# A change to a kernel

A Trainium2 kernel in Tile for eight cores. Each change is traced through the code before it is run; then its result is given, and at the end why.

## The inputs

From the reference program:

~~~python
kernel_name = 'mk_macaron_d1_jaxref_r4_a535d3'
~~~

The reference program's inputs, by name, type and shape, before any split over the cores:

~~~text
L0_attn_x: bfloat16 [1, 4096, 256]
L0_attn_WQ: bfloat16 [16, 16, 256]
L0_attn_WK: bfloat16 [16, 16, 256]
L0_attn_WV: bfloat16 [16, 16, 256]
L0_attn_WO: bfloat16 [16, 256, 16]
L0_ffn_W_exp: bfloat16 [256, 1024]
L0_ffn_b_exp: bfloat16 [1024]
L0_ffn_up_weights: bfloat16 [10, 512, 2, 2]
L0_ffn_up_bias: bfloat16 [1024]
L0_ffn_down_weights: bfloat16 [10, 512, 2, 2]
L0_ffn_W_con: bfloat16 [1024, 256]
L0_ffn_b_con: bfloat16 [256]
L0_ffn_down_bias: bfloat16 [256]
~~~

## The kernel

This version passes the check below.

~~~python
import numpy as np
import ml_dtypes
from concourse import mybir
import concourse.bass as bass
BF = mybir.dt.bfloat16
F32 = mybir.dt.float32
AF = mybir.ActivationFunctionType
ALU = mybir.AluOpType
SAFE = 57600.0
GROUP = [list(range(8))]
ALL8 = ("core_a", "core_b", "hbm")
EPS = 1e-5
def input_shard_spec():
    return {
        "L0_ffn_W_exp": (None, ALL8),
        "L0_ffn_b_exp": (ALL8,),
        "L0_ffn_up_bias": (ALL8,),
    }
def _bf(a):
    return np.ascontiguousarray(a).astype(ml_dtypes.bfloat16)
def _tables():
    p = np.arange(64)
    i = np.arange(128)
    rep = np.zeros((64, 14, 128), np.float32)
    for k in range(7):
        for ik in range(2):
            rep[:, 2 * k + ik, :] = ((p[:, None] >> k) == (i[None, :] >> (k + 1))) & (((i[None, :] >> k) & 1) == ik)
    msk = np.zeros((64, 128), np.float32)
    off = 0
    for k in range(7):
        s = 1 << k
        msk[:, off:off + s] = (p[:, None] & (s - 1)) == np.arange(s)[None, :]
        off += s
    fold = np.concatenate([rep.reshape(64, -1), msk], axis=1)
    ident = np.eye(128, dtype=np.float32)
    hmask = ((i[:, None] // 16) == np.arange(8)[None, :]).astype(np.float32)
    gen = np.concatenate([ident, hmask], axis=1)
    r = np.arange(128)
    causal = np.zeros((8, 128, 16), np.float32)
    sel = np.zeros((8, 128, 8), np.float32)
    for c in range(8):
        causal[c] = r[:, None] <= (16 * c + np.arange(16))[None, :]
        sel[c, :, c] = 1.0
    core = np.concatenate([causal, sel], axis=2)
    e16 = np.zeros((16, 8, 128), np.float32)
    for b in range(8):
        e16[b, b, :] = 1.0
        e16[8 + b, b, :] = 1.0
    past = np.zeros((8, 128, 8, 128), np.float32)
    p8, u16 = r // 16, r % 16
    for c in range(8):
        for t in range(8):
            past[c, :, t, :] = np.where((t < p8)[:, None] | ((t == p8)[:, None] & (r[None, :] <= (16 * c + u16)[:, None])), 0.0, -1e30)
    return _bf(fold), _bf(gen), _bf(core), _bf(e16.reshape(16, 1024)), _bf(past.reshape(8, 128, 1024))
def _zero_fill(eng, ap):
    eng.memset(ap, 0.0)
def kernel(tc, ins, outs):
    nc = tc.nc
    v, s, g, pe = nc.vector, nc.scalar, nc.gpsimd, nc.tensor
    ET = mybir.EngineType
    x = ins["L0_attn_x"]
    out = outs[0]
    t_fold, t_gen, t_core, t_e16, t_past = _tables()
    d_past = nc.inline_tensor(t_past, name="c_past")
    d_fold = nc.inline_tensor(t_fold, name="c_fold")
    d_gen = nc.inline_tensor(t_gen, name="c_gen")
    d_core = nc.inline_tensor(t_core, name="c_core")
    d_e16 = nc.inline_tensor(t_e16, name="c_esel")
    pid = nc.partition_id()
    with (
        tc.sbuf_pool(name="w", bufs=1) as wp,
        tc.sbuf_pool(name="a", bufs=2) as ap,
        tc.psum_pool(name="ps", bufs=2) as pp,
    ):
        def big():
            return pp.tile([128, 1536], F32, name="psS", tag="S", bufs=2)
        def misc(dt=F32, tag="m"):
            return pp.tile([128, 512 if dt == F32 else 1024], dt, name="psM", tag=tag, bufs=1)
        def bcast(dst, src, pat="R p f -> S p R f", **kw):
            return (dst, src, pat, kw)
        def gather(*items):
            with tc.collective(replica_groups=GROUP, shared_outs=[d[:] for d, _, _, _ in items], sems=len(items)) as cc:
                incs = [cc.remote_dma_broadcast_einops(d[:], sr, remote_sem=r, repeat=pat, **kw)
                        for r, (d, sr, pat, kw) in zip(cc.sems, items)]
                for r, inc, (d, _, _, _) in zip(cc.sems, incs, items):
                    cc.wait_inc(r, inc, acquire=[d[:]])
        wlo = wp.tile([64, 2, 7, 4], BF, name="wlo")
        for ud, nm in enumerate(("up", "down")):
            srcv = ins[f"L0_ffn_{nm}_weights"][0:7].rearrange("k (c p) a b -> c p k (a b)", c=8)
            nc.sync.dma_start(out=wlo[:, ud, :, :], in_=srcv[bass.ds(pid, 1)].rearrange("o p k e -> (o p) k e"))
        fold = wp.tile([64, 15 * 128], BF, name="fold", tag="r3")
        s.dma_start(out=fold[:], in_=d_fold[:, :])
        gen = wp.tile([128, 136], BF, name="gen")
        g.dma_start(out=gen[:], in_=d_gen[:, :])
        ident = gen[:, 0:128]
        hmask = gen[:, 128:136]
        wexp = wp.tile([128, 2, 128], BF, name="wexp")
        s.dma_start(out=wexp[:], in_=ins["L0_ffn_W_exp"][:, :].rearrange("(h p) i -> p h i", p=128))
        wexpT = wp.tile([128, 258], BF, name="wexpT")
        g.dma_start(out=wexpT[:, 256:257], in_=ins["L0_ffn_b_exp"][:].unsqueeze(1))
        whi = wp.tile([128, 2, 12, 4], BF, name="whi")
        for ud, nm in enumerate(("up", "down")):
            srcv = ins[f"L0_ffn_{nm}_weights"][7:10].rearrange("k (n p) a b -> p (k n) (a b)", p=128)
            g.dma_start(out=whi[:, ud, :, :], in_=srcv)
        core = wp.tile([128, 24], BF, name="core")
        nc.sync.dma_start(out=core[:], in_=d_core[bass.ds(pid, 1)].rearrange("o p f -> (o p) f"))
        causal = core[:, 0:16]
        sel = core[:, 16:24]
        xt = wp.tile([128, 4, 256], BF, name="xt")
        xv = x[0].rearrange("(i t c u) d -> i t c u d", i=4, t=8, c=8, u=16)
        for i in range(4):
            nc.sync.dma_start(out=xt[:, i, :], in_=xv[i, :, bass.ds(pid, 1), :, :])
        wcon = wp.tile([128, 8, 256], BF, name="wcon", tag="r0")
        g.dma_start(out=wcon[:], in_=ins["L0_ffn_W_con"][:, :].rearrange("(b p) n -> p b n", p=128))
        ub = wp.tile([128, 1], BF, name="ub")
        g.dma_start(out=ub[:], in_=ins["L0_ffn_up_bias"][:].unsqueeze(1))
        wqkv = wp.tile([128, 3, 2, 256], BF, name="wqkv", tag="r4")
        for j, nm in enumerate(("WQ", "WK", "WV")):
            nc.sync.dma_start(out=wqkv[:, j, :, :], in_=ins[f"L0_attn_{nm}"].rearrange("h k d -> (h k) d").rearrange("(m p) d -> p m d", p=128))
        brow = wp.tile([2, 256], BF, name="brow")
        nc.sync.dma_start(out=brow[0:1, :], in_=ins["L0_ffn_b_con"][:].unsqueeze(0))
        nc.sync.dma_start(out=brow[1:2, :], in_=ins["L0_ffn_down_bias"][:].unsqueeze(0))
        esel = wp.tile([16, 1024], BF, name="esel")
        nc.sync.dma_start(out=esel[:], in_=d_e16[:, :])
        won = wp.tile([128, 2, 16, 16], BF, name="won", tag="r6")
        for m in range(2):
            nc.sync.dma_start(out=won[:, m, :, :], in_=ins["L0_attn_WO"][:, 128 * m:128 * (m + 1), :].rearrange("h p v -> p h v"))
        wup = wp.tile([128, 8, 260], BF, name="wup")
        wdn = wp.tile([128, 8, 256], BF, name="wdn")
        bias16 = wp.tile([16, 128], BF, name="bias16")
        ones8 = wp.tile([8, 128], BF, name="ones8")
        ones2 = ones8[0:2, :]
        sq = [wp.tile([128, 4, 128], BF, name=f"sq{i}") for i in range(4)]
        nm = wp.tile([8, 4, 4], F32, name="nm")
        flag = wp.tile([128, 1], mybir.dt.int32, name="flag")
        expo = wp.tile([128, 4], F32, name="expo")
        hmf = wp.tile([128, 8], F32, name="hmf")
        wT = wp.tile([128, 3, 2, 256], BF, name="wT")
        woT = wp.tile([128, 2, 256], BF, name="woT")
        pdg = [wp.tile([128, 16, 128], BF, name=f"pdg{t}") for t in range(8)]
        x1 = [wp.tile([128, 256], F32, name=f"x1_{i}") for i in range(4)]
        x2 = [wp.tile([128, 256], F32, name=f"x2_{i}") for i in range(4)]
        qm = [wp.tile([128, 2, 8, 128], BF, name=f"qm{i}") for i in range(4)]
        kraw = [wp.tile([128, 8, 256], BF, name=f"kraw{i}") for i in range(4)]
        kall = [wp.tile([128, 2, 8, 128], BF, name=f"kall{i}") for i in range(4)]
        vall = [wp.tile([128, 8, 272], BF, name=f"vall{i}") for i in range(4)]
        xnT1 = [wp.tile([128, 2, 128], BF, name=f"xnT1_{i}") for i in range(4)]
        gT1 = [wp.tile([128, 8, 128], BF, name=f"gT1_{i}") for i in range(4)]
        vl = [wp.tile([128, 16, 17], BF, name=f"vl{i}") for i in range(2)]
        def stats(src, mv):
            st = ap.tile([128, 6], F32, name="st", tag="st")
            v.bn_stats(st[:], src)
            v.bn_aggr(mv, st[:])
        def rstd_of(var, n):
            rs = ap.tile([128, n], F32, name="rs", tag="rs")
            ve = ap.tile([128, n], F32, name="ve", tag="ve")
            v.tensor_scalar(ve[:], var, EPS, None, op0=ALU.add)
            g.tensor_tensor(rs[:], ve[:], expo[:, 0:n], op=ALU.pow)
            return rs
        def norm(src, mean, rs):
            xn = ap.tile([128, 256], BF, name="xn", tag="xn")
            v.tensor_scalar(xn[:], src, mean, rs, op0=ALU.subtract, op1=ALU.mult)
            return xn
        def transp(xn, p):
            for h in range(2):
                pe.transpose(p[:, 128 * h:128 * (h + 1)], xn[:, 128 * h:128 * (h + 1)], ident)
        def two(p):
            return p[:, 0:256].rearrange("p (a b) -> p a b", a=2)
        def up_bank(xnT, ph, q, b0, b1, bias=True):
            for b in range(b0, b1):
                for h in range(2):
                    pe.matmul(ph[:, 128 * b:128 * (b + 1)], lhsT=wup[:, 4 * q + b, 128 * h:128 * (h + 1)], rhs=xnT[:, h, :],
                              start=(b == 0 and h == 0), stop=(not bias and b == 3 and h == 1), skip_group_check=True)
            if b1 == 4 and bias:
                pe.matmul(ph[:, 0:512], lhsT=bias16[:], rhs=esel[:, 512 * q:512 * (q + 1)], start=False, stop=True, skip_group_check=True)
        def down(gT, py, b0=0, b1=8):
            if b0 == 0:
                pe.matmul(py, lhsT=ones2, rhs=brow[:], start=True, stop=False)
            for b in range(b0, b1):
                pe.matmul(py, lhsT=gT[:, b, :], rhs=wdn[:, b, :], start=False, stop=(b == 7))
        wsrc = wp.tile([128, 128], BF, name="wsrc")
        def warm(ps, n):
            for _ in range(n):
                pe.matmul(ps[:, 1024:1152], lhsT=wsrc[:], rhs=wsrc[:], start=True, stop=True, skip_group_check=True)
        with tc.manual_schedule(engines={ET.PE, ET.Activation, ET.DVE, ET.Pool}):
            v.memset(wsrc[:], 1.0)
            idle = big()
            warm(idle, 30)
            s.preload_act_table(AF.Gelu)
            v.memset(ones8[:], 1.0)
            v.memset(expo[:], -0.5)
            for k in range(2):
                v.memset(vl[k][:, :, 16:17], 1.0)
            yT = wp.tile([128, 258], BF, name="yT")
            v.memset(yT[:, 257:258], 0.0)
            wul = wp.tile([128, 260], BF, name="wul")
            v.memset(wul[:, 258:260], 0.0)
            v.tensor_copy(hmf[:], hmask)
            pt = misc(BF)
            for h in range(2):
                pe.transpose(pt[:, 128 * h:128 * (h + 1)], wexp[:, h, :], ident)
            s.copy(wexpT[:, 0:256], pt[:, 0:256])
            mlo = [wp.tile([128, 128], BF, name=f"mlo{u}") for u in range(2)]
            mch = [wp.tile([128, 128], F32, name=f"mch{u}") for u in range(2)]
            mbase = 15 * 128 - 128
            def lowmat(u, fps, between=None):
                off = 0
                offs = []
                for k in range(7):
                    S = 1 << k
                    xk = wp.tile([64, S, 4], BF, name=f"xk{u}{k}")
                    v.tensor_tensor(xk[:], fold[:, mbase + S - 1:mbase + 2 * S - 1].unsqueeze(2).broadcast_to([64, S, 4]),
                                    wlo[:, u, k, :].unsqueeze(1).broadcast_to([64, S, 4]), op=ALU.mult)
                    xf = xk[:].rearrange("p b (e i) -> p (b e) i", i=2)
                    for ik in range(2):
                        pe.matmul(fps[:, off:off + 2 * S], lhsT=fold[:, (2 * k + ik) * 128:(2 * k + ik + 1) * 128],
                                  rhs=xf[:, :, ik], start=(ik == 0), stop=(ik == 1))
                    if k < 5:
                        warm(idle, 1)
                    offs.append(off)
                    off += 2 * S
                if between:
                    between()
                cur, nxt = mch
                v.tensor_copy(cur[:, 0:2], fps[:, 0:2])
                for k in range(1, 7):
                    S = 1 << k
                    f = fps[:, offs[k]:offs[k] + 2 * S].rearrange("p (l e) -> p e l", e=2)
                    dst = (mlo[u] if k == 6 else nxt)[:, 0:2 * S].rearrange("p (e l) -> p e l", e=2)
                    v.tensor_tensor(dst, f, cur[:, 0:S].unsqueeze(1).broadcast_to([128, 2, S]), op=ALU.mult)
                    cur, nxt = nxt, cur
            lowmat(0, misc(tag="acc"))
            warm(idle, 24)
            h7 = whi[:, :, 0:4, :].rearrange("p u n (e i) -> p u n e i", e=2)
            h8 = whi[:, :, 4:8, :].rearrange("p u n (e i) -> p u n e i", e=2)
            h9 = whi[:, :, 8:12, :].rearrange("p u n (e i) -> p u n e i", e=2)
            chi = wp.tile([128, 2, 8, 8], F32, name="chi")
            c78 = wp.tile([128, 2, 8, 4], F32, name="c78")
            def chipath(u):
                for i9 in range(2):
                    for i8 in range(2):
                        c0 = 2 * i8 + 4 * i9
                        o = c78[:, u, c0:c0 + 2, :].rearrange("p i (b a) -> p i b a", b=2)
                        w7 = h7[:, u, i8 + 2 * i9, :, :].rearrange("p a i -> p i a").unsqueeze(2).broadcast_to([128, 2, 2, 2])
                        w8 = h8[:, u, 2 * i9:2 * i9 + 2, :, i8].rearrange("p a b -> p b a").unsqueeze(1).broadcast_to([128, 2, 2, 2])
                        g.tensor_tensor(o, w7, w8, op=ALU.mult)
                for i9 in range(2):
                    for j9 in range(2):
                        o = chi[:, u, 4 * i9:4 * i9 + 4, 4 * j9:4 * j9 + 4]
                        w9 = h9[:, u, :, j9, i9].unsqueeze(1).broadcast_to([128, 4, 4])
                        g.tensor_tensor(o, c78[:, u, 4 * i9:4 * i9 + 4, :], w9, op=ALU.mult)
            tmpc = wp.tile([128, 2, 8, 8], F32, name="tmpc")
            cown = wp.tile([128, 2, 8], F32, name="cown")
            selu = sel.unsqueeze(1).broadcast_to([128, 8, 8])
            def own(u):
                src = chi[:, u, :, :] if u == 0 else chi[:, u, :, :].rearrange("p a b -> p b a")
                v.tensor_tensor(tmpc[:, u, :, :], src, selu, op=ALU.mult)
                v.tensor_reduce(cown[:, u, :], tmpc[:, u, :, :], axis=mybir.AxisListType.X, op=ALU.add)
            chipath(0)
            for t in range(1, 5):
                _zero_fill(g, pdg[t][:, :, 0:16 * t])
            py = misc()
            pe.matmul(py[:, 0:257], lhsT=mlo[0][:], rhs=wexpT[:, 0:257], start=True, stop=True)
            warm(idle, 16)
            mv1 = wp.tile([128, 4, 2], F32, name="mv1")
            stats(xt[:, 0, :], mv1[:, 0, :])
            v.tensor_copy(yT[:, 0:257], py[:, 0:257])
            yall = wp.tile([128, 8, 258], BF, name="yall", tag="r1")
            gather(bcast(yall, yT[:]))
            own(0)
            diag = wp.tile([128, 8, 128], BF, name="diag", tag="r5")
            for c in range(8):
                s.activation(diag[:, c, :], ident, AF.Copy, scale=cown[:, 0, c:c + 1])
            chipath(1)
            _zero_fill(g, pdg[5][:, :, 0:80])
            lowmat(1, misc(tag="acc"), lambda: (stats(xt[:, 1, :], mv1[:, 1, :]), stats(xt[:, 2, :], mv1[:, 2, :])))
            warm(idle, 36)
            own(1)
            stats(xt[:, 3, :], mv1[:, 3, :])
            rs1 = rstd_of(mv1[:, :, 1], 4)
            pu = misc(tag="acc")
            pbi = misc()
            for c in range(8):
                pe.matmul(pbi[:, 0:1], lhsT=diag[:, c, :], rhs=yall[:, c, 256:257], start=(c == 0), stop=(c == 7))
            for h in range(2):
                for c in range(8):
                    pe.matmul(pu[:, 128 * h:128 * (h + 1)], lhsT=yall[:, c, 128 * h:128 * (h + 1)], rhs=diag[:, c, :], start=(c == 0), stop=(c == 7))
            bsum = wp.tile([128, 1], F32, name="bsum")
            v.tensor_tensor(bsum[:], pbi[:, 0:1], ub[:], op=ALU.add)
            v.tensor_copy(wul[:, 256:257], bsum[:])
            v.tensor_tensor(wul[:, 257:258], bsum[:], wul[:, 256:257], op=ALU.subtract)
            s.copy(wul[:, 0:256], pu[:, 0:256])
            gather(bcast(wup, wul[:]))
            pln = pp.tile([128, 3072], BF, name="psL", tag="S", bufs=2)
            def ln1_norm(i0):
                return [norm(xt[:, i, :], mv1[:, i, 0:1], rs1[:, i:i + 1]) for i in range(i0, i0 + 2)]
            def ln1_T(i0, xs):
                for i, xn in enumerate(xs):
                    for h in range(2):
                        o = 256 * (i0 + i) + 128 * h
                        pe.transpose(pln[:, o:o + 128], xn[:, 128 * h:128 * (h + 1)], ident)
            def ln1_copy(i0):
                for i in range(i0, i0 + 2):
                    v.tensor_copy(xnT1[i][:], pln[:, 256 * i:256 * (i + 1)].rearrange("p (a b) -> p a b", a=2))
            xs = ln1_norm(0)
            pd = misc(BF)
            pe.transpose(pd[:, 0:128], mlo[1][:], ident)
            mdT = wp.tile([128, 128], BF, name="mdT")
            v.tensor_copy(mdT[:], pd[:, 0:128])
            ln1_T(0, xs)
            warm(idle, 6)
            mdl = wp.tile([128, 8, 128], BF, name="mdl")
            for c in range(8):
                if c % 2:
                    s.activation(mdl[:, c, :], mdT[:], AF.Copy, scale=cown[:, 1, c:c + 1])
                else:
                    v.tensor_scalar(mdl[:, c, :], mdT[:], cown[:, 1, c:c + 1], None, op0=ALU.mult)
            pw = misc(tag="acc")
            for c in range(8):
                pe.matmul(pw[:, 0:256], lhsT=mdl[:, c, :], rhs=wcon[:, c, :], start=(c == 0), stop=(c == 7))
            wdl = wp.tile([128, 256], BF, name="wdl")
            s.copy(wdl[:], pw[:, 0:256])
            gather(bcast(wdn, wdl[:]))
            ln1_copy(0)
            xs = ln1_norm(2)
            ln1_T(2, xs)
            warm(idle, 8)
            bcol = wp.tile([128, 2, 8], BF, name="bcol")
            v.tensor_copy(bcol[:], wup[:, :, 256:258].rearrange("p b e -> p e b"))
            for t in range(6, 8):
                _zero_fill(g, pdg[t][:, :, 0:16 * t])
            def wtrans(j, tag):
                pq = misc(BF, tag=tag)
                for dh in range(2):
                    for m in range(2):
                        pe.transpose(pq[:, 256 * dh + 128 * m:256 * dh + 128 * (m + 1)], wqkv[:, j, m, 128 * dh:128 * (dh + 1)], ident)
                s.copy(wT[:, j, :, :], pq[:, 0:512].rearrange("p (a b) -> p a b", a=2))
            ln1_copy(2)
            bfull = wp.tile([128, 8], F32, name="bfull")
            v.tensor_tensor(bfull[:], wup[:, :, 256], wup[:, :, 257], op=ALU.add)
            def up_gelu(i):
                ph = big()
                for q in range(2):
                    up_bank(xnT1[i], ph[:, 512 * q:512 * (q + 1)], q, 0, 4)
                    yield
                s.activation(gT1[i][:], ph[:, 0:1024].rearrange("p (a b) -> p a b", a=8), AF.Gelu)
                yield
            pb = misc(BF)
            pe.transpose(pb[0:16, 0:128], bcol[:].rearrange("p e b -> p (e b)"), ident)
            v.tensor_copy(bias16[:], pb[0:16, 0:128])
            ug = [up_gelu(i) for i in range(4)]
            for _ in range(3):
                next(ug[0])
            wtrans(1, "acc")
            def qkv(i, tags=("m", "m")):
                py = misc(tag=tags[0])
                down(gT1[i], py[:, 0:256], 0, 3)
                yield
                down(gT1[i], py[:, 0:256], 3, 6)
                yield
                down(gT1[i], py[:, 0:256], 6, 8)
                v.scalar_tensor_tensor(x1[i][:], py[:, 0:256], 0.5, xt[:, i, :], op0=ALU.mult, op1=ALU.add)
                mv = ap.tile([128, 2], F32, name="mv", tag="mv")
                stats(x1[i][:], mv[:])
                rs = rstd_of(mv[:, 1:2], 1)
                xn = norm(x1[i][:], mv[:, 0:1], rs[:, 0:1])
                for _ in range(4 if i == 1 else 3):
                    yield
                p = misc(BF, tag=tags[1])
                transp(xn, p)
                xnT = ap.tile([128, 2, 128], BF, name="xnT2", tag="xnT2")
                v.tensor_copy(xnT[:], two(p))
                yield
                keep = []
                def squares():
                    g.tensor_tensor(sq[i][:, 0:2, :], keep[0][:], keep[0][:], op=ALU.mult)
                    g.tensor_tensor(sq[i][:, 2:4, :], kl[:].rearrange("p (a b) -> p a b", a=2), kl[:].rearrange("p (a b) -> p a b", a=2), op=ALU.mult)
                def qpart():
                    pq = misc(tag=tags[0])
                    for m in range(2):
                        for h in range(2):
                            pe.matmul(pq[:, 128 * m:128 * (m + 1)], lhsT=wT[:, 0, h, 128 * m:128 * (m + 1)], rhs=xnT[:, h, :], start=(h == 0), stop=(h == 1))
                    ql = ap.tile([128, 2, 128], BF, name="ql", tag="ql")
                    v.tensor_copy(ql[:], two(pq))
                    keep.append(ql)
                    for h in range(8):
                        (g if i == 0 and h > 5 else v).tensor_scalar(qm[i][:, :, h, :], ql[:], hmf[:, h:h + 1], None, op0=ALU.mult)
                if i > 0:
                    qpart()
                    yield
                kl = ap.tile([128, 256], BF, name="kl", tag="kl")
                pk = misc(tag=tags[0])
                for m in range(2):
                    for h in range(2):
                        pe.matmul(pk[:, 128 * m:128 * (m + 1)], lhsT=wT[:, 1, h, 128 * m:128 * (m + 1)], rhs=xnT[:, h, :], start=(h == 0), stop=(h == 1))
                v.tensor_copy(kl[:], pk[:, 0:256])
                yield
                pv = misc(tag=tags[1])
                for h in range(2):
                    pe.matmul(pv[:, 0:256], lhsT=xnT[:, h, :], rhs=wT[:, 2, h, :], start=(h == 0), stop=(h == 1))
                vli = vl[i % 2]
                (s.copy if i == 0 else v.tensor_copy)(vli[:, :, 0:16], pv[:, 0:256].rearrange("p (a b) -> p a b", a=16))
                gather(bcast(kraw[i], kl[:]),
                       bcast(vall[i], vli[:].rearrange("p a b -> p (a b)"), "R (t u) f -> S (R u) t f", sizes=dict(t=8, u=16)))
                if i > 0:
                    squares()
                yield
                if i == 0:
                    qpart()
                    squares()
            def place_k(i):
                for m in range(2):
                    v.tensor_copy(kall[i][:, m, :, :].rearrange("p t (r u) -> p t r u", r=8),
                                  kraw[i][:, :, 128 * m:128 * (m + 1)].rearrange("p r (t u) -> p t r u", t=8))
            def run(gen_, n=99):
                for _ in range(n):
                    if next(gen_, 0) == 0:
                        break
            q0 = qkv(0, ("m", "acc"))
            q1 = qkv(1)
            next(ug[1])
            run(q0, 3)
            run(ug[1])
            wtrans(2, "m")
            wtrans(0, "acc")
            run(ug[2])
            run(q0)
            run(ug[3])
            s.preload_act_table(AF.Exp)
            place_k(0)
            run(q1, 3)
        def norms(i):
            pn = misc()
            pe.matmul(pn[0:8, 0:512], lhsT=hmask, rhs=sq[i][:].rearrange("p a b -> p (a b)"), start=True, stop=True)
            v.tensor_reduce(nm[:, i, :], pn[0:8, 0:512].rearrange("p (j f) -> p j f", j=4), axis=mybir.AxisListType.X, op=ALU.max)
            yield
        def verdict():
            nmx = wp.tile([8, 4], F32, name="nmx")
            v.tensor_reduce(nmx[:], nm[:].rearrange("p i j -> p j i"), axis=mybir.AxisListType.X, op=ALU.max)
            nall = wp.tile([8, 8, 4], F32, name="nall")
            gather(bcast(nall, nmx[:]))
            nch = wp.tile([8, 4], F32, name="nch")
            v.tensor_reduce(nch[:], nall[:].rearrange("p r j -> p j r"), axis=mybir.AxisListType.X, op=ALU.max)
            prod = wp.tile([8, 2], F32, name="prod")
            v.tensor_tensor(prod[:], nch[:, 0:2], nch[:, 2:4], op=ALU.mult)
            ok = wp.tile([8, 2], BF, name="ok")
            v.tensor_scalar(ok[:], prod[:], SAFE, None, op0=ALU.is_le)
            for _ in range(6):
                yield
            pn = misc()
            pe.matmul(pn[:, 0:2], lhsT=ones8[:], rhs=ok[:], start=True, stop=True)
            cnt = wp.tile([128, 1], F32, name="cnt")
            v.tensor_reduce(cnt[:], pn[:, 0:2], axis=mybir.AxisListType.X, op=ALU.add)
            v.tensor_scalar(flag[:], cnt[:], 15.5, None, op0=ALU.is_lt)
            yield
        def wo_rows():
            pq = misc(BF)
            for hh in range(2):
                for m in range(2):
                    pe.transpose(pq[:, 256 * hh + 128 * m:256 * hh + 128 * (m + 1)], won[:, m, 8 * hh:8 * (hh + 1), :].rearrange("p a b -> p (a b)"), ident)
            v.tensor_copy(woT[:], pq[:, 0:512].rearrange("p (a b) -> p a b", a=2))
            yield
        def units_of(i):
            quads = [(T, qd) for T in range(8 * i) for qd in range(4)]
            full = [("f", i, quads[k:k + 3]) for k in range(0, len(quads), 3)]
            dg = []
            for tt in range(7, -1, -1):
                if 128 - 16 * tt > 64:
                    dg += [("d", i, tt, 0), ("d", i, tt, 1)]
                else:
                    dg += [("d", i, tt, 2)]
            return full + dg
        units = [u for i in range(4) for u in units_of(i)]
        last_of = {}
        first_of = {}
        for a, u in enumerate(units):
            last_of[u[1]] = a
            first_of.setdefault(u[1], a)
        def score(u):
            ps = big()
            i = u[1]
            if u[0] == "f":
                for b, (T, qd) in enumerate(u[2]):
                    m, j = qd // 2, qd % 2
                    pe.matmul(ps[:, 512 * b:512 * (b + 1)], lhsT=kall[T // 8][:, m, T % 8, :], rhs=qm[i][:, m, 4 * j:4 * j + 4, :], start=True, stop=True)
            else:
                tt, mm = u[2], u[3]
                lo = 16 * tt
                n = 128 - lo
                for j in range(2):
                    if mm < 2:
                        pe.matmul(ps[:, 512 * j:512 * j + 4 * n], lhsT=kall[i][:, mm, tt, :], rhs=qm[i][:, mm, 4 * j:4 * j + 4, lo:128], start=True, stop=True)
                    else:
                        pe.matmul(ps[:, 512 * j:512 * j + 8 * n], lhsT=kall[i][:, j, tt, :], rhs=qm[i][:, j, :, lo:128], start=True, stop=True)
            return ps
        def expo_of(u, ps):
            i = u[1]
            if u[0] == "f":
                nb = len(u[2])
                pt = ap.tile([128, 12, 128], BF, name="pt", tag="pt", bufs=3)
                s.activation(pt[:, 0:4 * nb, :], ps[:, 0:512 * nb].rearrange("p (a b) -> p a b", b=128), AF.Exp, scale=0.25)
                return [(T, 4 * qd + a, pt[:, 4 * b + a, :]) for b, (T, qd) in enumerate(u[2]) for a in range(4)]
            tt, mm = u[2], u[3]
            lo = 16 * tt
            n = 128 - lo
            pd = pdg[tt]
            h0, nh = (8 * mm, 8) if mm < 2 else (0, 16)
            src = ps[:, 0:1024].rearrange("p (j f) -> p j f", j=2)[:, :, 0:nh // 2 * n].rearrange("p j (a b) -> p j a b", b=n)
            s.activation(pd[:, h0:h0 + nh, lo:128].rearrange("p (j a) b -> p j a b", j=2), src, AF.Exp, scale=0.25)
            v.tensor_tensor(pd[:, h0:h0 + nh, lo:lo + 16], pd[:, h0:h0 + nh, lo:lo + 16], causal.unsqueeze(1).broadcast_to([128, nh, 16]), op=ALU.mult)
            return [(8 * i + tt, h, pd[:, h, :]) for h in range(h0, h0 + nh)]
        accs = {}
        def weigh(a, items):
            i = units[a][1]
            st = a == first_of[i]
            if st:
                accs[i] = misc(tag="acc")
            for k, (T, h, p) in enumerate(items):
                pe.matmul(accs[i][:, 17 * h:17 * h + 17], lhsT=p, rhs=vall[T // 8][:, T % 8, 17 * h:17 * h + 17],
                          start=(st and k == 0), stop=(a == last_of[i] and k == len(items) - 1), skip_group_check=True)
        def normalize(i):
            accv = accs[i][:, 0:272].rearrange("p (a b) -> p a b", a=16)
            rec = ap.tile([128, 16], F32, name="rec", tag="rec")
            v.reciprocal(rec[:], accv[:, :, 16])
            at = ap.tile([128, 16, 16], BF, name="at", tag="at")
            v.tensor_tensor(at[:], accv[:, :, 0:16], rec[:].unsqueeze(2).broadcast_to([128, 16, 16]), op=ALU.mult)
            return at
        hpre = [wp.tile([128, 1024], F32, name=f"hpre{i}", tag=f"r{i}") for i in range(3)]
        xnT3 = [wp.tile([128, 2, 128], BF, name=f"xnT3_{i}") for i in range(4)]
        def post(i, at):
            p = misc(BF)
            transp(at[:].rearrange("p a b -> p (a b)"), p)
            aT = ap.tile([128, 2, 128], BF, name="aT", tag="aT")
            v.tensor_copy(aT[:], two(p))
            yield
            po = misc()
            for h in range(2):
                pe.matmul(po[:, 0:256], lhsT=aT[:, h, :], rhs=woT[:, h, :], start=(h == 0), stop=(h == 1))
            v.tensor_tensor(x2[i][:], po[:, 0:256], x1[i][:], op=ALU.add)
            yield from second_half(i, i < 3)
        def second_half(i, spread):
            mv = ap.tile([128, 2], F32, name="mv", tag="mv")
            stats(x2[i][:], mv[:])
            rs = rstd_of(mv[:, 1:2], 1)
            xn = norm(x2[i][:], mv[:, 0:1], rs[:, 0:1])
            yield
            yield
            p = misc(BF)
            transp(xn, p)
            v.tensor_copy(xnT3[i][:], two(p))
            yield
            if spread:
                for q in range(2):
                    ph = misc()
                    for b in range(4):
                        up_bank(xnT3[i], ph[:, :], q, b, b + 1, False)
                        if b < 3:
                            yield
                    v.tensor_tensor(hpre[i][:, 512 * q:512 * (q + 1)].rearrange("p (b f) -> p b f", b=4), ph[:, :].rearrange("p (b f) -> p b f", b=4),
                                    bfull[:, 4 * q:4 * q + 4].unsqueeze(2).broadcast_to([128, 4, 128]), op=ALU.add)
                    yield
        og = [wp.tile([128, 8, 256], BF, name=f"og{i}") for i in range(4)]
        def attend_max(i, past):
            nb = 2 * (i + 1)
            at = ap.tile([128, 16, 16], BF, name="ats", tag="ats", bufs=1)
            for m in range(2):
                with tc.For_i(0, 8) as h:
                    def scores(kb):
                        c, t0 = kb // 2, 4 * (kb % 2)
                        ps = misc()
                        pe.matmul(ps[:, 0:512], lhsT=qm[i][:].rearrange("p m h q -> p (m h q)")[:, bass.ds(h * 128 + 1024 * m, 128)],
                                  rhs=kall[c][:, m, t0:t0 + 4, :], start=True, stop=True)
                        if c < i:
                            return ps[:, 0:512]
                        sm = wp.tile([128, 512], F32, name="sm", tag="r4")
                        v.tensor_tensor(sm[:], ps[:, 0:512], past[:, 128 * t0:128 * t0 + 512], op=ALU.add)
                        return sm[:]
                    mx = ap.tile([128, 8], F32, name="mx", tag="mx", bufs=1)
                    for kb in range(nb):
                        v.tensor_reduce(mx[:, kb:kb + 1], scores(kb), axis=mybir.AxisListType.X, op=ALU.max)
                    nmax = ap.tile([128, 2], F32, name="nmax", tag="nmax", bufs=1)
                    v.tensor_reduce(nmax[:, 0:1], mx[:, 0:nb], axis=mybir.AxisListType.X, op=ALU.max)
                    v.tensor_scalar(nmax[:, 1:2], nmax[:, 0:1], -0.25, None, op0=ALU.mult)
                    o = ap.tile([128, 17], F32, name="o", tag="o", bufs=1)
                    v.memset(o[:], 0.0)
                    for kb in range(nb):
                        c, t0 = kb // 2, 4 * (kb % 2)
                        pb_ = wp.tile([128, 512], BF, name="pb", tag="r5")
                        s.activation(pb_[:], scores(kb), AF.Exp, scale=0.25, bias=nmax[:, 1:2])
                        pT = misc(BF)
                        for t in range(4):
                            pe.transpose(pT[:, 128 * t:128 * (t + 1)], pb_[:, 128 * t:128 * (t + 1)], ident)
                        pk_ = ap.tile([128, 512], BF, name="pk", tag="pk", bufs=1)
                        v.tensor_copy(pk_[:], pT[:, 0:512])
                        po = misc()
                        for t in range(4):
                            pe.matmul(po[:, 0:17], lhsT=pk_[:, 128 * t:128 * (t + 1)],
                                      rhs=vall[c][:, t0 + t, bass.ds(h * 17 + 136 * m, 17)], start=(t == 0), stop=(t == 3))
                        v.tensor_tensor(o[:], po[:, 0:17], o[:], op=ALU.add)
                    rc = ap.tile([128, 1], F32, name="rc", tag="rc", bufs=1)
                    v.reciprocal(rc[:], o[:, 16:17])
                    v.tensor_scalar(at[:].rearrange("p a b -> p (a b)")[:, bass.ds(h * 16 + 128 * m, 16)], o[:, 0:16], rc[:, 0:1], None, op0=ALU.mult)
            p = misc(BF)
            transp(at[:].rearrange("p a b -> p (a b)"), p)
            aT = ap.tile([128, 2, 128], BF, name="aTs", tag="aTs", bufs=1)
            v.tensor_copy(aT[:], two(p))
            po = misc()
            for h in range(2):
                pe.matmul(po[:, 0:256], lhsT=aT[:, h, :], rhs=woT[:, h, :], start=(h == 0), stop=(h == 1))
            return po[:, 0:256]
        def with_max():
            past = wp.tile([128, 1024], BF, name="past", tag="r3")
            g.dma_start(out=past[:], in_=d_past[bass.ds(pid, 1)].rearrange("o p f -> (o p) f"))
            sends = []
            for i in range(4):
                v.tensor_tensor(x2[i][:], attend_max(i, past), x1[i][:], op=ALU.add)
                for _ in second_half(i, False):
                    pass
                for q in range(2):
                    ph = misc()
                    up_bank(xnT3[i], ph[:, :], q, 0, 4)
                    s.activation(gT1[i][:, 4 * q:4 * q + 4, :], ph[:, :].rearrange("p (a b) -> p a b", a=4), AF.Gelu)
                sends.append(emit(i, gT1[i]))
            gather(*sends)
            for i in range(4):
                store(g, i)
        def store(eng, i):
            eng.dma_start(out=out[0, 1024 * i:1024 * (i + 1), :].rearrange("(t q) d -> q t d", t=8), in_=og[i][:])
        def emit(i, gt, tag="m"):
            py = misc(tag=tag)
            down(gt, py[:, 0:256])
            xo = ap.tile([128, 256], BF, name="xo", tag="xo", bufs=4)
            v.scalar_tensor_tensor(xo[:], py[:, 0:256], 0.5, x2[i][:], op0=ALU.mult, op1=ALU.add)
            return bcast(og[i], xo[:], "R (t u) f -> S (R u) t f", sizes=dict(t=8, u=16))
        with tc.manual_schedule(engines={ET.PE, ET.Activation}):
            fill = [q1, qkv(2), qkv(3), wo_rows()] + [norms(i) for i in range(4)] + [verdict()]
            sc = {}
            placed = {0}
            def ensure(u):
                if u[1] not in placed:
                    placed.add(u[1])
                    place_k(u[1])
            for a in range(2):
                ensure(units[a])
                sc[a] = score(units[a])
            prev = None
            for a, u in enumerate(units):
                items = expo_of(u, sc.pop(a))
                if a + 2 < len(units):
                    ensure(units[a + 2])
                    sc[a + 2] = score(units[a + 2])
                if prev is not None:
                    weigh(a - 1, prev)
                    if a - 1 == last_of[units[a - 1][1]]:
                        i = units[a - 1][1]
                        fill.append(post(i, normalize(i)))
                prev = items
                while fill and next(fill[0], 0) == 0:
                    fill.pop(0)
            assert not fill
            weigh(len(units) - 1, prev)
            idle = big()
            warm(idle, 6)
            p3 = post(3, normalize(3))
            for i in range(3):
                s.activation(gT1[i][:], hpre[i][:].rearrange("p (a b) -> p a b", a=8), AF.Gelu)
            next(p3)
            warm(idle, 6)
            next(p3)
            sends = [emit(0, gT1[0], "acc"), emit(1, gT1[1], "acc")]
            for _ in range(2):
                next(p3)
            ph = big()
            for q in range(2):
                up_bank(xnT3[3], ph[:, 512 * q:512 * (q + 1)], q, 0, 4)
            s.activation(gT1[3][:], ph[:, 0:1024].rearrange("p (a b) -> p a b", a=8), AF.Gelu)
            sends.append(emit(2, gT1[2], "acc"))
            sends.append(emit(3, gT1[3]))
            gather(*sends)
        for i in range(4):
            store(nc.sync, i)
        big_scores = nc.values_load(flag[0:1, 0:1], min_val=0, max_val=1)
        with tc.If(big_scores > 0):
            with_max()
~~~

## The check

Each version is built for the chip and then run in the instruction-level simulator with its race detector on. The run must end, and the outputs must be finite and agree with the reference within bounds. A version can fail by a data race, a semaphore race, a deadlock, NaN or inf, wrong values, a read of memory that it has not written, or a refusal by the build. The simulator fills memory that was never written with NaN and refuses most reads of bytes that still belong to an earlier tile. Tile gives a tile its slot at its first write; tiles of one tag take their slots in the order in which the code first writes them, while other ready work may be reordered; a deadlock over slots is found when the kernel is built.

## Change 1, to the kernel above

~~~diff
--- before.py
+++ after.py
@@ -463,12 +463,14 @@
         def units_of(i):
             quads = [(T, qd) for T in range(8 * i) for qd in range(4)]
             full = [("f", i, quads[k:k + 3]) for k in range(0, len(quads), 3)]
-            dg = []
+            banks = []
             for tt in range(7, -1, -1):
-                if 128 - 16 * tt > 64:
-                    dg += [("d", i, tt, 0), ("d", i, tt, 1)]
-                else:
-                    dg += [("d", i, tt, 2)]
+                nh = 16 if tt > 5 else 8 if tt > 3 else 4
+                banks += [(tt, h0, nh) for h0 in range(0, 16, nh)]
+            dg, k = [], 0
+            for n in (3, 3, 3, 3, 3, 3, 2, 2):
+                dg.append(("d", i, banks[k:k + n]))
+                k += n
             return full + dg
         units = [u for i in range(4) for u in units_of(i)]
         last_of = {}
@@ -484,14 +486,14 @@
                     m, j = qd // 2, qd % 2
                     pe.matmul(ps[:, 512 * b:512 * (b + 1)], lhsT=kall[T // 8][:, m, T % 8, :], rhs=qm[i][:, m, 4 * j:4 * j + 4, :], start=True, stop=True)
             else:
-                tt, mm = u[2], u[3]
-                lo = 16 * tt
-                n = 128 - lo
-                for j in range(2):
-                    if mm < 2:
-                        pe.matmul(ps[:, 512 * j:512 * j + 4 * n], lhsT=kall[i][:, mm, tt, :], rhs=qm[i][:, mm, 4 * j:4 * j + 4, lo:128], start=True, stop=True)
-                    else:
-                        pe.matmul(ps[:, 512 * j:512 * j + 8 * n], lhsT=kall[i][:, j, tt, :], rhs=qm[i][:, j, :, lo:128], start=True, stop=True)
+                for b, (tt, h0, nh) in enumerate(u[2]):
+                    lo = 16 * tt
+                    n = 128 - lo
+                    for k in range(0, nh, min(nh, 8)):
+                        m, h = (h0 + k) // 8, (h0 + k) % 8
+                        w = min(nh, 8)
+                        pe.matmul(ps[:, 512 * b + k * n:512 * b + (k + w) * n], lhsT=kall[i][:, m, tt, :], rhs=qm[i][:, m, h:h + w, lo:128],
+                                  start=True, stop=True, skip_group_check=True)
             return ps
         def expo_of(u, ps):
             i = u[1]
@@ -500,15 +502,24 @@
                 pt = ap.tile([128, 12, 128], BF, name="pt", tag="pt", bufs=3)
                 s.activation(pt[:, 0:4 * nb, :], ps[:, 0:512 * nb].rearrange("p (a b) -> p a b", b=128), AF.Exp, scale=0.25)
                 return [(T, 4 * qd + a, pt[:, 4 * b + a, :]) for b, (T, qd) in enumerate(u[2]) for a in range(4)]
-            tt, mm = u[2], u[3]
-            lo = 16 * tt
-            n = 128 - lo
-            pd = pdg[tt]
-            h0, nh = (8 * mm, 8) if mm < 2 else (0, 16)
-            src = ps[:, 0:1024].rearrange("p (j f) -> p j f", j=2)[:, :, 0:nh // 2 * n].rearrange("p j (a b) -> p j a b", b=n)
-            s.activation(pd[:, h0:h0 + nh, lo:128].rearrange("p (j a) b -> p j a b", j=2), src, AF.Exp, scale=0.25)
-            v.tensor_tensor(pd[:, h0:h0 + nh, lo:lo + 16], pd[:, h0:h0 + nh, lo:lo + 16], causal.unsqueeze(1).broadcast_to([128, nh, 16]), op=ALU.mult)
-            return [(8 * i + tt, h, pd[:, h, :]) for h in range(h0, h0 + nh)]
+            items = []
+            b = 0
+            while b < len(u[2]):
+                tt, h0, nh = u[2][b]
+                c = 1
+                while b + c < len(u[2]) and u[2][b + c][0] == tt:
+                    c += 1
+                lo = 16 * tt
+                n = 128 - lo
+                h1 = h0 + c * nh
+                src = ps[:, 512 * b:512 * (b + c)].rearrange("p (c f) -> p c f", c=c)[:, :, 0:nh * n].rearrange("p c (a q) -> p c a q", q=n)
+                s.activation(pdg[tt][:, h0:h1, lo:128].rearrange("p (c a) q -> p c a q", c=c), src, AF.Exp, scale=0.25)
+                with tc.high_priority():
+                    v.tensor_tensor(pdg[tt][:, h0:h1, lo:lo + 16], pdg[tt][:, h0:h1, lo:lo + 16],
+                                    causal.unsqueeze(1).broadcast_to([128, h1 - h0, 16]), op=ALU.mult)
+                items += [(8 * i + tt, h, pdg[tt][:, h, :]) for h in range(h0, h1)]
+                b += c
+            return items
         accs = {}
         def weigh(a, items):
             i = units[a][1]
@@ -518,6 +529,9 @@
             for k, (T, h, p) in enumerate(items):
                 pe.matmul(accs[i][:, 17 * h:17 * h + 17], lhsT=p, rhs=vall[T // 8][:, T % 8, 17 * h:17 * h + 17],
                           start=(st and k == 0), stop=(a == last_of[i] and k == len(items) - 1), skip_group_check=True)
+        def keep_warm(i, n):
+            for _ in range(n):
+                pe.matmul(accs[i][:, 384:512], lhsT=wsrc[:], rhs=wsrc[:], start=False, stop=False, skip_group_check=True)
         def normalize(i):
             accv = accs[i][:, 0:272].rearrange("p (a b) -> p a b", a=16)
             rec = ap.tile([128, 16], F32, name="rec", tag="rec")
@@ -654,20 +668,25 @@
                     if a - 1 == last_of[units[a - 1][1]]:
                         i = units[a - 1][1]
                         fill.append(post(i, normalize(i)))
+                    if u[1] == 0 or (u[1] == 3 and u[0] == "d"):
+                        keep_warm(u[1], 4)
                 prev = items
                 while fill and next(fill[0], 0) == 0:
                     fill.pop(0)
             assert not fill
             weigh(len(units) - 1, prev)
             idle = big()
-            warm(idle, 6)
+            warm(idle, 10)
             p3 = post(3, normalize(3))
             for i in range(3):
                 s.activation(gT1[i][:], hpre[i][:].rearrange("p (a b) -> p a b", a=8), AF.Gelu)
             next(p3)
             warm(idle, 6)
             next(p3)
-            sends = [emit(0, gT1[0], "acc"), emit(1, gT1[1], "acc")]
+            warm(idle, 4)
+            sends = [emit(0, gT1[0], "acc")]
+            warm(idle, 8)
+            sends.append(emit(1, gT1[1], "acc"))
             for _ in range(2):
                 next(p3)
             ph = big()
~~~

### Trace

1. The hunks in order.
 - `units_of`: diagonal units become lists of `(tt, h0, nh)` banks, 8 units per chunk where there were 12. This alters the indices in `units`, `first_of` and `last_of`.
 - `score`: the diagonal branch writes up to three 512-column banks of a `big()` tile (tag `S`) from `kall[i]` and `qm[i]`.
 - `expo_of`: one Exp per run of equal `tt` into `pdg[tt]`, then the causal multiply on the Vector engine under `tc.high_priority()`.
 - `keep_warm`: matmuls into `accs[i][:, 384:512]` (tag `acc`, one bank), `start=False`.
 - Main loop: calls `keep_warm(u[1], 4)`.
 - Tail: more `warm(idle, ...)` matmuls, and the two first `emit` calls split.

2. Bank list. tt = 7 and 6 give one entry each (nh 16), tt = 5 and 4 two each (nh 8), tt = 3 to 0 four each (nh 4): 2 + 4 + 16 = 22. The slice counts sum to 6·3 + 2·2 = 22, so no bank is lost. Units by hand: first `(7,0,16),(6,0,16),(5,0,8)`; fourth `(3,12,4),(2,0,4),(2,4,4)`; last `(0,8,4),(0,12,4)`. Every (tt, head) pair appears once.

3. Does a bank overflow? Columns are nh·n: tt 7: 16·16 = 256; tt 6: 16·32 = 512; tt 5: 8·48 = 384; tt 4: 8·64 = 512; tt 3: 4·80 = 320; tt 0: 4·128 = 512. None exceeds 512 fp32, one bank. For nh = 16 two matmuls with `start=True` share a bank on disjoint columns: k = 0 writes 0 to 8n, k = 8 writes 8n to 16n. The Trainium skill's page "PSUM — Partial Sum Buffer" states that the first-matmul flag clears bits, not data. Neither half accumulates afterwards, so the first half's values survive. Closed.

4. Head indices: `(h0 + k) // 8, (h0 + k) % 8`. For (3,12,4): m = 1, h = 4, w = 4, so `qm[i][:, 1, 4:8, 48:128]`, heads 12 to 15. For (6,0,16), k = 8: m = 1, h = 0, w = 8. These agree with h0:h1 in `pdg`.

5. Exp shapes. First unit, b = 2: tt 5, c = 1, `src` is [128,1,8,48], destination heads 0:8, columns 80:128. Third unit: c = 3, nh = 4, `src` [128,3,4,80], destination heads 0:12 as (3,4). Only columns 0:nh·n of each bank are read, all written in step 3. The items then read `pdg[tt][:, h, :]` whole; columns below 16·tt were zeroed by `_zero_fill(g, pdg[t][:, :, 0:16 * t])` for t = 1 to 4, 5, and 6 to 7. The mask multiply touches `lo:lo + 16`, which Exp has just written, and Tile orders the tracked accesses. Closed.

6. `keep_warm`. Does `accs[i]` exist, and are its bits disturbed? At a = 1, `weigh(0, prev)` has just created `accs[0]` with `start=True`, which clears the whole bank's bits. Columns 384:512 are first overwritten, then accumulate 128 per matmul, finite. Heads occupy columns 0:272, disjoint. No start flag is set, so the running sums keep their bits. For chunk 0 the last call is at a = 7, before `weigh(7)` with `stop=True` at a = 8. For chunk 3 the diagonal units come after `first_of[3]`, so `accs[3]` exists. `normalize` reads only 0:272. Closed.

7. Fewer units also means that the units of the next chunk arrive earlier relative to `fill`. Is chunk 1's data traced before it is read? The new index arithmetic: chunk 0 has no full units, as `range(8 * i)` is empty, and 8 diagonal ones: units 0 to 7. `units[8]` is chunk 1's first. The old list put that at index 12.

8. `ensure(units[a + 2])` reaches `units[8]` at a = 6 and calls `place_k(1)`, because `placed = {0}`. That executes `v.tensor_copy(kall[i][:, m, :, :]..., kraw[i][...])` with i = 1. The only writer of `kraw[1]` is `gather(bcast(kraw[i], kl[:]), ...)` inside `qkv(1)`.

9. Yields of `qkv(1)`: 1 after blocks 0:3; 2 after 3:6; 3 to 6 from `for _ in range(4 if i == 1 else 3): yield`; 7 after `xnT`; 8 after `qpart()`; 9 after `kl`; 10 after the gather and `squares()`. `run(q1, 3)` performs three `next` calls and stops at yield 3; a yield returns None, which is not 0.

10. The loop line `while fill and next(fill[0], 0) == 0` makes one advance per iteration, at the end of the body. a = 0 reaches yield 4, a = 1 yield 5, a = 2 yield 6, a = 3 yield 7, a = 4 yield 8 (so `qm[1]` is written), a = 5 yield 9 (`kl`), a = 6 yield 10, which traces the gather. Within a = 6, however, the order is `expo_of`, `ensure(units[8])`, `score`, `weigh`, and only then `fill`. So `place_k(1)` is traced before the gather, by one step.

11. Does the old count resolve it? With 12 units, `ensure` reached chunk 1 at a = 10, four iterations after the gather at a = 6. The margin was four fill steps and is now minus one.

12. Could anything else order it? Tile derives dependencies from the order of access in the code. When `place_k(1)` is traced, `kraw[1]` has had no write, so no read-after-write edge to the gather can exist; the gather comes later as a write after the read. `kraw{i}` has its own name and one buffer, so no older contents are meant. `placed.add(1)` means `place_k(1)` is never repeated. The copy therefore reads bytes nobody wrote as `kraw[1]`, on every schedule. The scores of `units[8]` themselves use `kall[0]` and `qm[1]`, which are written, but the copy into `kall[1]` has already happened and the diagonal units of chunk 1 would use it.

13. Other chunks. `qkv(2)` starts at a = 7 and has nine yields, so its gather is traced at a = 15; chunk 2 begins at unit 8 + 11 + 8 = 27, ensured at a = 25. `qkv(3)` gathers at a = 24; chunk 3 begins at 27 + 22 + 8 = 57, ensured at a = 55. Both are in order. Fill demand is 7 + 9 + 9 + 1 + 4 + 7 + 3·12 = 73 steps against 97 units, and `post(2)` is appended at a = 57, so `assert not fill` holds.

14. The tail: `warm` writes `idle[:, 1024:1152]` before `ph = big()` takes the other `S` slot, and the split `emit` calls keep their order on `acc`. `wsrc` is memset at the start. Closed.

15. One fault stands: `place_k(1)` at a = 6 reads `kraw[1]` ahead of its only write, certain on every schedule. It is met as a read of a tile that was never written. NaN through `kall[1]` would be its later consequence, and a refusal while building is the other form it might take. The forecast is a read of unwritten memory.

Verdict before the run: it reads memory that it has not written, or goes out of bounds (chance of passing: 3 in 100).

### Result

The version read memory that it had not written, or went out of bounds.

~~~text
concourse.bass_interp.WorkerFailure: Worker process crashed during simulation: 1 (exit code 1), 2 (exit code 1), 3 (exit code 1), 4 (exit code 1), 5 (exit code 1), 6 (exit code 1), 7 (exit code 1), 8 (exit code 1)
Worker 1 raised RuntimeError: Attempt to read data for sbuf tensor kraw1_182 (id: 55) accessed memory that's uninitialized
(The other workers' errors are in this exception's `raised`, and on stderr.)
~~~

## Trying a fix

Steps 8 to 12 already found this fault: `kraw1_182` in worker 1's message is `kraw[1]`, which `place_k(1)` reads at a = 6, one fill step ahead of its gather. The eight-unit diagonal list set it off. Only chunk 1's diagonal units need `kall[1]`, so `ensure` can wait for those.

~~~diff
--- before.py
+++ after.py
@@ -652,5 +652,5 @@
             placed = {0}
             def ensure(u):
-                if u[1] not in placed:
+                if u[0] == "d" and u[1] not in placed:
                     placed.add(u[1])
                     place_k(u[1])
~~~

Chunk 1's eleven full units read `kall[0]`, so its first diagonal unit is 19 and `place_k(1)` is traced at a = 17, after the gather at a = 6. Chunks 2 and 3 are placed at a = 47 and 87, after gathers at 15 and 24. Every chunk still has diagonal units, so all of `kall` is filled. No tile or fill step is added. The remaining risk is a fault in the bank packing or `keep_warm` that the crash hid. Chance of passing: 90 in 100.

The patched version passed the check.

The run confirms that moving `ensure` to diagonal units cures the fault; the patched version was not run on a chip. It keeps the whole change and gives up only early copies: chunks 2 and 3 are placed at a = 47 and 87 where they were at 25 and 55. "Only chunk 1's diagonal units need `kall[1]`" is false: full units of chunks 2 and 3 read it through `kall[T // 8]`, later, as does `attend_max`.

## Why change 1 failed

The rule comes from the language: Tile orders conflicting accesses as the code traces them, and the `acquire=` of `cc.wait_inc` makes this core's later accesses to the named buffers wait for the count, not its earlier ones. A read traced before the gather gets no edge from the gather's write and does not wait for the count.

Before the change, 12 units protected these lines: `ensure` reached chunk 1 at a = 10.

A chip would be harmed: `kall[1]` would hold stale bytes, which later scores read. That follows from the code; no chip was run.

The trace in hindsight. The forecast was right. Steps 8 to 10 decided it, and they hold; recounting the ten yields of `qkv(1)`, the starts 8, 27 and 57, and the 73 fill steps confirms the numbers.

Step 11 is false as to the four in the words "The margin was four fill steps and is now minus one": between the gather at the end of a = 6 and `ensure` at a = 10 only the fills of a = 7, 8 and 9 fall, so the slack was three. The minus one is right.

The failing result settles step 12's claim that nothing else had written `kraw[1]`. In the patched version the check found no second fault in the bank packing or `keep_warm`, in line with steps 2 to 6. No step rested on left-out lines.

To carry over. When a change alters a list of work units that also paces generators advanced once per iteration, recount at which iteration each look-ahead read is traced against the step that traces the write it needs.
